# A change to a kernel

A Trainium2 kernel in raw Bass. Each change is traced through the code before it is run; then its result is given, and at the end why.

## The inputs

From the reference program:

~~~python
kernel_name = 'mk_vit_tower_cls_d2_tok_img2048_r4_3a06da'
~~~

The reference program's inputs, by name, type and shape:

~~~text
x: float32 [32, 64, 64, 2]
cls_tok: float32 [1, 1, 512]
L0_tok_A: float32 [64, 64, 64, 2]
L0_tok_B: float32 [64, 64, 2]
L0_tok_log_dt: float32 [64, 1]
L0_attn_norm_w: float32 [512]
L0_attn_in_proj_w: float32 [2048, 512]
L0_attn_conv_w: float32 [1024, 1, 4]
L0_attn_conv_b: float32 [1024]
L0_attn_x_proj_w: float32 [33, 1024]
L0_attn_dt_w: float32 [1024, 1]
L0_attn_dt_b: float32 [1024]
L0_attn_A_log: float32 [1024, 16]
L0_attn_D_param: float32 [1024]
L0_attn_out_proj_w: float32 [512, 1024]
L0_ffn_router_w: float32 [32, 512]
L0_ffn_gate_w: float32 [32, 192, 512]
L0_ffn_up_w: float32 [32, 192, 512]
L0_ffn_down_w: float32 [32, 512, 192]
L1_attn_W_qkv: float32 [1536, 512]
L1_attn_W_o: float32 [512, 512]
L1_ffn_weight: float32 [512, 512]
L1_ffn_bias: float32 [512]
~~~

## The kernel

This version passes the check below. Parts that the changes do not touch are left out, as marked.

~~~python
from contextlib import ExitStack
import concourse.bass as bass
from concourse import mybir
F32 = mybir.dt.float32
ALU = mybir.AluOpType
ACT = mybir.ActivationFunctionType
AX = mybir.AxisListType
P = 128
HEADS = 64
NS = 64
BATCH = 32
TOK = HEADS + 1
# ... lines 13 to 21 left out
HN = NS
def ssm_kernels(nc, hT, ident, A_cols, A_left, B_in, C_in, log_dt, cls_tok, slots_d, after):
    used = []
    with ExitStack() as ctx:
        def sb(name, shape):
            return ctx.enter_context(nc.sbuf_tensor("a_" + name, shape, F32))
        def sem(name):
            used.append(nc.alloc_semaphore(name="a_" + name))
# ... lines 30 to 51 left out
        bank = [ctx.enter_context(nc.psum_tensor(f"a_bank{u}", [P, 2, 512], F32)) for u in range(UN)]
        small_in, dt_ready, setup, cleared, c_in = map(
            sem, ("small_in", "dt_ready", "setup", "cleared", "c_in"))
        raw_in = [sem(f"raw_in{u}") for u in range(UN)]
        summed, sums_t, maxed, spread_t, alpha, scaled = map(
            sem, ("summed", "sums_t", "maxed", "spread_t", "alpha", "scaled"))
        mm_done, left_ready, made, right_ready, y_ready, h_ready = map(
            sem, ("mm_done", "left_ready", "made", "right_ready", "y_ready", "h_ready"))
        b_ready, tr_done, u_ready, v_top, v_ready, bc_ready, l_ready, k_ready = map(
            sem, ("b_ready", "tr_done", "u_ready", "v_top", "v_ready", "bc_ready", "l_ready", "k_ready"))
# ... lines 62 to 98 left out
        def _(pe):
            pe.wait_ge(setup, 2)
            def sums(g, u):
                pe.wait_ge(summed, after_round(g + 1, u, 6))
                pe.transpose(bank[u][0:2 * NH, 1, 0:P], rs[u][:, :], ident[:, :]).then_inc(sums_t, 1)
# ... lines 104 to 125 left out
            def turn(src, u):
                for h in range(u * NH, (u + 1) * NH):
                    mm = pe.transpose(out(u)[0:HN, h % NH, :], src[:, h, 0:HN], ident[:, :])
                mm.then_inc(tr_done, 1)
            def step(g, u, s):
                m = 1 << s
                if s == 0:
                    pe.wait_ge(u_ready, after_round(g + 1, u, 2))
# ... lines 134 to 187 left out
        def _(act):
            act.wait_ge(small_in, 48)
            act.activation(dth[:, :], dth[:, :], ACT.Exp).then_inc(dt_ready, 1)
            hv = hT[:, :, :].rearrange("p j (c t) -> p j c t", t=TOK)
            for g in range(GROUPS):
# ... lines 193 to 196 left out
                for u in range(UN):
                    act.wait_ge(tr_done, after_round(g * STEPS + 1, u))
                    act.activation(U[0:HN, hs(u), 0:HN], out(u)[0:HN, :, 0:HN], ACT.Copy).then_inc(u_ready, 1)
                    act.activation(U[HN:P, hs(u), 0:HN], out(u)[0:HN, :, HN:P], ACT.Copy, scale=-1.0).then_inc(u_ready, 1)
# ... lines 201 to 215 left out
        def _(dve):
# ... lines 217 to 221 left out
            dve.wait_ge(dt_ready, 1)
# ... lines 223 to 228 left out
            def heads(ap, n=NH):
                return ap.unsqueeze(1).broadcast_to([ap.shape[0], n, ap.shape[1]])
            eye = ident[:, 0:HN]
            def prepare(g, u, step):
# ... lines 233 to 235 left out
                if step == 0:
                    dve.wait_ge(raw_in[u], g * 32 + 32)
                    dve.tensor_tensor(at.rearrange("p h (s n) -> p h s n", s=2), at.rearrange("p h (s n) -> p h s n", s=2),
                                      coefV[:, here, :].unsqueeze(3).broadcast_to([P, NH, 2, HN]), ALU.mult).then_inc(summed, 1)
                    dve.tensor_tensor(m, m, coefM[:, here].unsqueeze(2).broadcast_to([P, NH, HN]), ALU.mult).then_inc(summed, 1)
                elif step == 1:
                    dve.wait_ge(summed, base * 6 + 2)
                    dve.tensor_tensor(at, at, heads(ident[:, :]), ALU.add).then_inc(summed, 1)
                    dve.tensor_tensor(m, m, heads(eye), ALU.add).then_inc(summed, 1)
                elif step == 2:
# ... lines 246 to 248 left out
                elif step == 3:
# ... lines 250 to 254 left out
                    dve.tensor_scalar(dg[u][:, :], ident[0:2 * NH, 0:2 * NH], top[u][:, 0:1], None, ALU.mult).then_inc(maxed, 1)
                elif step == 4:
# ... lines 257 to 262 left out
                else:
                    dve.wait_ge(alpha, base * 3 + 3)
                    spread = al[u][:, :].unsqueeze(2).broadcast_to([P, NH, HN])
# ... lines 266 to 270 left out
            def residual(g, u):
                dve.wait_ge(mm_done, after_round(g * MMS + 1, u))
                dve.tensor_tensor(N[:, hs(u), HN:2 * HN], heads(eye), out(u)[:, :, HN:P], ALU.subtract).then_inc(made, 1)
                dve.wait_ge(made, after_round(3 * g + 1, u))
                right_of(N, u, HN, right_ready)
# ... lines 276 to 281 left out
            def start_cayley(g, u):
                dve.wait_ge(y_ready, after_round((g + 1) * (NIT - 1), u))
                dve.scalar_tensor_tensor(out=V[:, hs(u), 0:HN], in0=N[:, hs(u), 0:HN], scalar=2.0, in1=heads(eye),
                                         op0=ALU.mult, op1=ALU.subtract).then_inc(made, 1)
# ... lines 286 to 314 left out
            dve.tensor_copy(hv[:, :, :, 0], cls[:, :].unsqueeze(2).broadcast_to([P, FT, BATCH])).then_inc(setup, 1)
            dve.memset(zero[:, :, :], 0.0).then_inc(setup, 1)
            dve.wait_ge(setup, 11)
            for g in range(GROUPS):
                for u in range(UN):
                    residual(g, u)
# ... lines 321 to 365 left out
ET = DI // P
# ... lines 367 to 370 left out
MB = 2
MT = MB * TOK
MG = BATCH // MB
PIECES = ((0, 1, 2), (3, 4, 5), (6, 7))
# ... lines 375 to 382 stand in the diff
        def sb(name, shape):
            return ctx.enter_context(nc.sbuf_tensor("m_" + name, shape, F32))
        self.w_in = sb("w_in", [P, FT, 2 * DI])
# ... lines 386 to 394 left out
        self.loaded = ctx.enter_context(nc.semaphore("m_weights"))
# ... lines 396 to 401 left out
def mamba(nc, hT, ident, mean_w, xs_d, w):
    HN = ST // 2
    NU = ET * 2
    NB = 4
    UNIT = HN * MT
    with ExitStack() as ctx:
        def sb(name, shape):
            return ctx.enter_context(nc.sbuf_tensor("m_" + name, shape, F32))
        def sem(name):
            return ctx.enter_context(nc.semaphore("m_" + name))
# ... lines 412 to 420 left out
        scale = sb("scale", [P, 2, MT])
        eps = sb("eps", [P, 2])
        xc = [sb(f"xc{i}", [P, ET, MT]) for i in range(2)]
        zs = [sb(f"zs{i}", [P, ET, MT]) for i in range(2)]
        dt = [sb(f"dt{i}", [P, ET, MT]) for i in range(2)]
        y = [sb(f"y{i}", [P, ET, MT]) for i in range(2)]
        ex = sb("ex", [P, ET, MT])
        e1 = sb("e1", [P, ET, MT])
        lp = sb("lp", [P, ET, MT])
        xs = sb("xs", [XP, MT])
        BC = [sb(f"BC{i}", [P, 2 * ST, MT]) for i in range(2)]
        dA = [sb(f"dA{i}", [P, HN, MT]) for i in range(NB)]
        hs = [sb(f"hs{i}", [P, HN, MT]) for i in range(NB)]
        own = ctx.enter_context(nc.psum_tensor("m_own", [P, 3, 512], F32))
        py = [ctx.enter_context(nc.psum_tensor(f"m_py{i}", [P, 512], F32)) for i in range(2)]
        pw = [ctx.enter_context(nc.psum_tensor(f"m_pw{i}", [P, 512], F32)) for i in range(3)]
        flat = own[:, :, :].rearrange("p a c -> p (a c)")
        bu = flat[:, 0:UNIT]
        du = [flat[:, UNIT + i * MT:UNIT + (i + 1) * MT] for i in range(3)]
        A_exp, zeros_set, pick_set, skip_set, scaled = map(sem, ("A_exp", "zeros_set", "pick_set", "skip_set", "scaled"))
        mean_done, dev_ready, sq_ready, var_done, var_ready, ln_ready, scale_ready, xg_ready, n_ready, n_added = map(
            sem, ("mean_done", "dev_ready", "sq_ready", "var_done", "var_ready", "ln_ready", "scale_ready", "xg_ready", "n_ready", "n_added"))
        in_done, tap0, conv_ready, taps = map(sem, ("in_done", "tap0", "conv_ready", "taps"))
        u_ready, z_ready, xs_done, xs_ready, xs_out, BC_in, s_done = map(
            sem, ("u_ready", "z_ready", "xs_done", "xs_ready", "xs_out", "BC_in", "s_done"))
        x_ready, ln_steps, log_steps, dt_ready, du_ready = map(
            sem, ("x_ready", "ln_steps", "log_steps", "dt_ready", "du_ready"))
        dA_ready, bu_ready, scanned, prod_ready, summed = map(sem, ("dA_ready", "bu_ready", "scanned", "prod_ready", "summed"))
        y_ready, out_done, h_ready = map(sem, ("y_ready", "out_done", "h_ready"))
        block = ctx.enter_context(nc.Block())
        def images(ap):
            return ap.rearrange("p (b t) -> p b t", t=TOK)
        def rows(ap, n):
            return ap.rearrange("p (j t) -> p j t", t=MT)[:, 0:n, :]
        @block.sync
        def _(sp):
            def inputs(q, b, used):
# ... lines 458 to 462 left out
                if used is not None:
                    sp.wait_ge(prod_ready, used * NU)
# ... lines 465 to 468 left out
            with sp.Fori(0, MG // 2 - 1) as i:
# ... lines 470 to 472 left out
        def _(pe):
            def mean(q, bank):
                for k in range(FT):
                    mm = pe.matmul(py[bank][:, MT:2 * MT], mean_w[:, :], hT[:, k, bass.ds(q * MT, MT)], start=(k == 0), stop=(k == FT - 1))
                mm.then_inc(mean_done, 1)
            def var(q, bank):
                pe.wait_ge(sq_ready, q + 1)
                for k in range(FT):
                    mm = pe.matmul(py[bank][:, MT:2 * MT], mean_w[:, :], sq[:, k, :], start=(k == 0), stop=(k == FT - 1))
                mm.then_inc(var_done, 1)
            def in_piece(q, b, side, j, first=False):
                if side == 1:
                    pe.wait_ge(conv_ready, q * ET + PIECES[j][-1] + 1)
                elif j == 0:
# ... lines 487 to 490 left out
                elif not first:
                    if j == 1:
                        pe.wait_ge(x_ready, q * ET)
# ... lines 494 to 500 left out
            def x_proj(q, b):
                pe.wait_ge(u_ready, q + 1)
                pe.wait_ge(z_ready, q * NP + 1)
                for k in range(ET):
                    mm = pe.matmul(pw[0][0:XP, 0:MT], w_x[:, k, :], xc[b][:, k, :], start=(k == 0), stop=(k == ET - 1))
# ... lines 506 to 510 left out
            def out_tiles(g, b, part, last=False):
# ... lines 512 to 517 left out
                elif not last:
                    pe.wait_ge(xs_ready, g + 3)
                for at, m in enumerate((0, 1, 2) if part == 0 else (3,)):
                    for k in range(ET):
                        mm = pe.matmul(pw[2 - 2 * part][:, at * MT:(at + 1) * MT], w_out[:, k, m * P:(m + 1) * P], y[b][:, k, :],
                                       start=(k == 0), stop=(k == ET - 1))
                mm.then_inc(out_done, 1)
            def turn(g, b, first=False, last=False, more=True):
                for u in range(NU):
                    k, half = divmod(u, 2)
                    if half == 0:
                        if k >= 2 or not first:
                            pe.wait_ge(y_ready, g * ET + k - 1)
                        if more and k == MEAN_OF:
                            mean(g + 2, k % 2)
                        if more and k == VAR_OF:
                            var(g + 2, k % 2)
                        pe.matmul(py[k % 2][:, 0:MT], skip[:, k, :], xc[b][:, k, :], start=True, stop=False)
                    pe.wait_ge(prod_ready, g * NU + u + 1)
                    for n in range(HN):
                        mm = pe.matmul(py[k % 2][:, 0:MT], ident[:, :], hs[u % NB][:, n, :],
                                       start=False, stop=(half == 1 and n == HN - 1))
                    mm.then_inc(summed, 1)
                    if not last:
                        if more and IN_AT <= u < IN_AT + NP:
                            in_piece(g + 2, b, 0, u - IN_AT)
                        if GATE_AT <= u < GATE_AT + NP:
                            in_piece(g + 1, 1 - b, 1, u - GATE_AT)
                        if u == XPROJ_AT:
                            x_proj(g + 1, 1 - b)
                        if u == SPREAD_AT:
                            spread_step(g + 1)
                    if not first and OUT_AT <= u < OUT_AT + 2:
                        out_tiles(g - 1, 1 - b, u - OUT_AT, last)
# ... lines 552 to 561 left out
            spread_step(0)
            pe.wait_ge(dev_ready, 2)
            var(1, 1)
            for j in range(NP):
                in_piece(1, 1, 0, j)
            pe.wait_ge(skip_set, ET)
            pe.wait_ge(var_ready, 2)
            turn(0, 0, first=True)
            with pe.Fori(0, MG // 2 - 2) as i:
                turn(i * 2 + 1, 1)
                turn(i * 2 + 2, 0)
            turn(MG - 3, 1)
            turn(MG - 2, 0, more=False)
            turn(MG - 1, 1, last=True, more=False)
            for part in range(2):
                out_tiles(MG - 1, 1, part, last=True)
        @block.scalar
        def _(act):
# ... lines 580 to 596 left out
            def tap_piece(q, b, j):
                act.wait_ge(in_done, q * 2 * NP + j + 1)
                for at, e in enumerate(PIECES[j]):
                    act.activation(xc[b][:, e, :], pw[j][:, at * MT:(at + 1) * MT], ACT.Identity, bias=conv_b[:, e:e + 1],
                                   scale=conv_w[:, e, KC - 1:KC]).then_inc(tap0, 1)
            def silus(q, b):
                act.wait_ge(conv_ready, (q + 1) * ET)
                act.activation(xc[b][:, :, :], xc[b][:, :, :], ACT.Silu).then_inc(u_ready, 1)
# ... lines 605 to 608 left out
                                   ACT.Silu).then_inc(z_ready, 1)
            def take_xs(q, first=False):
                if not first:
                    act.wait_ge(xs_out, q * 16)
                    act.wait_ge(s_done, q)
                act.wait_ge(xs_done, q + 1)
                act.activation(xs[:, :], pw[0][0:XP, 0:MT], ACT.Copy).then_inc(xs_ready, 1)
            def steps(q, b, first=False):
                act.wait_ge(s_done, q + 1)
                for e in range(ET):
                    act.activation(dt[b][:, e, :], pw[1][:, 0:MT], ACT.Identity, bias=dt_b[:, e:e + 1],
# ... lines 620 to 626 stand in the diff
                act.wait_ge(ln_steps, q * 5 + 2)
                act.activation(e1[:, :, :], ex[:, :, :], ACT.Identity, bias=1.0).then_inc(ln_steps, 1)
                act.activation(dt[b][:, :, :], dt[b][:, :, :], ACT.Relu).then_inc(ln_steps, 1)
# ... lines 630 to 638 stand in the diff
                        act.wait_ge(scanned, g * NU + u - NB + 1)
                    for n in range(HN):
                        at = k * ST + half * HN + n
                        act.activation(images(dA[u % NB][:, n, :])[:, :, 1:TOK], images(dt[b][:, k, :])[:, :, 1:TOK],
                                       ACT.Exp, scale=A[:, at:at + 1]).then_inc(dA_ready, 1)
                    if not last:
                        if TAP_AT <= u < TAP_AT + NP:
                            if u == TAP_AT and not first:
                                act.wait_ge(summed, g * NU)
                            tap_piece(g + 1, 1 - b, u - TAP_AT)
                        if u == SILU_AT:
                            silus(g + 1, 1 - b)
                        if u == TAKE_AT:
                            take_xs(g + 1)
                        if u == STEP_AT:
                            steps(g + 1, 1 - b)
                            if more:
                                log_var(g + 2)
                                root(g + 2)
            square(0, first=True)
            act.activation(A[:, :], A[:, :], ACT.Exp).then_inc(A_exp, 1)
            for k in range(FT // 2, FT):
                act.activation(w_in[:, k, :], w_in[:, k, :], ACT.Identity, scale=norm_w[:, k:k + 1]).then_inc(scaled, 1)
            log_var(0, first=True)
            root(0)
            for j in range(NP):
                tap_piece(0, 0, j)
            silus(0, 0)
            square(1)
            take_xs(0, first=True)
            log_var(1)
            root(1)
            steps(0, 0, first=True)
            turn(0, 0, first=True)
            with act.Fori(0, MG // 2 - 2) as i:
                turn(i * 2 + 1, 1)
                turn(i * 2 + 2, 0)
            turn(MG - 3, 1)
            turn(MG - 2, 0, more=False)
            turn(MG - 1, 1, last=True, more=False)
        @block.gpsimd
        def _(pool):
            unit = one[:, :].unsqueeze(2).broadcast_to([P, ET, MT])
# ... lines 682 to 685 left out
            def residual(q, step):
                if step == 0:
                    pool.wait_ge(scale_ready, q + 1)
                    pool.tensor_tensor(sq[:, :, :], dev[:, :, :], scale[:, 0, :].unsqueeze(1).broadcast_to([P, FT, MT]),
                                       ALU.mult).then_inc(n_ready, 1)
                else:
                    here = hT[:, :, bass.ds(q * MT, MT)]
                    pool.wait_ge(n_ready, q + 1)
                    pool.tensor_tensor(here, here, sq[:, :, :], ALU.add).then_inc(n_added, 1)
            def log_step(q, b, step):
                if step == 0:
                    pool.wait_ge(ln_steps, q * 5 + 5)
                    pool.tensor_tensor(e1[:, :, :], e1[:, :, :], unit, ALU.subtract).then_inc(log_steps, 1)
                elif step == 1:
                    pool.wait_ge(log_steps, q * 3 + 1)
                    pool.tensor_tensor(e1[:, :, :], ex[:, :, :], e1[:, :, :], ALU.subtract).then_inc(log_steps, 1)
                elif step == 2:
                    pool.wait_ge(log_steps, q * 3 + 2)
# ... lines 704 to 734 stand in the diff
            dve.memset(eps[:, 0:1], EPS).then_inc(zeros_set, 1)
            dve.memset(eps[:, 1:2], EPS * EPS).then_inc(zeros_set, 1)
            for i in range(NB):
                dve.memset(dA[i][:, :, :].rearrange("p n (b t) -> p n b t", t=TOK)[:, :, :, 0], 0.0).then_inc(zeros_set, 1)
            def deviations(q, bank, first=False):
# ... lines 740 to 743 left out
                dve.tensor_tensor(dev[:, :, :], hT[:, :, bass.ds(q * MT, MT)], py[bank][:, MT:2 * MT].unsqueeze(1).broadcast_to([P, FT, MT]),
                                  ALU.subtract).then_inc(dev_ready, 1)
            def take_var(q, bank, first=False):
# ... lines 747 to 749 left out
                dve.tensor_copy(variance[:, :], py[bank][:, MT:2 * MT]).then_inc(var_ready, 1)
            def scale_x(q, b):
                dve.wait_ge(scale_ready, q + 1)
                dve.tensor_tensor(xg[b][:, :, :], dev[:, :, :], scale[:, 1, :].unsqueeze(1).broadcast_to([P, FT, MT]),
                                  ALU.mult).then_inc(xg_ready, 1)
            def conv_piece(q, b, j):
# ... lines 756 to 758 left out
                for s in range(1, KC):
                    for at, e in enumerate(PIECES[j]):
                        to = images(xc[b][:, e, :])[:, :, s:TOK]
                        if s > 1:
                            dve.wait_ge(taps, done + n * (s - 2) + at + 1)
                        dve.scalar_tensor_tensor(out=to, in0=images(pw[j][:, at * MT:(at + 1) * MT])[:, :, 0:TOK - s],
# ... lines 765 to 772 stand in the diff
                dve.wait_ge(summed, g * NU + 2 * k + 2)
                if norm and k == MEAN_OF:
                    deviations(g + 2, k % 2)
                if norm and k == VAR_OF:
                    take_var(g + 2, k % 2)
                dve.tensor_tensor(y[b][:, k, :], py[k % 2][:, 0:MT], zs[b][:, k, :], ALU.mult).then_inc(y_ready, 1)
            def add_tiles(g, part):
                dve.wait_ge(out_done, g * 2 + part + 1)
# ... lines 781 to 785 left out
            def turn(g, b, first=False, last=False, more=True):
                for u in range(NU):
                    k, half = divmod(u, 2)
                    if u == 0:
                        dve.wait_ge(BC_in, (g + 1) * 16)
                    dve.wait_ge(du_ready, g * ET + k + 1)
                    if u > 0 or not first:
                        dve.wait_ge(scanned, g * NU + u)
                    dve.tensor_tensor(bu.rearrange("p (n t) -> p n t", t=MT), BC[b][:, half * HN:(half + 1) * HN, :],
                                      du[k % 3].unsqueeze(1).broadcast_to([P, HN, MT]), ALU.mult).then_inc(bu_ready, 1)
                    if half == 0:
                        if k >= 2:
                            finish_y(g, b, k - 2, more)
                        elif not first:
                            finish_y(g - 1, 1 - b, ET - 2 + k)
                    dve.wait_ge(bu_ready, g * NU + u + 1)
                    dve.wait_ge(dA_ready, (g * NU + u + 1) * HN)
                    if u >= NB or not first:
                        dve.wait_ge(summed, g * NU + u - NB + 1)
# ... lines 805 to 815 stand in the diff
                    if not last:
                        if CONV_AT <= u < CONV_AT + NP:
                            conv_piece(g + 1, 1 - b, u - CONV_AT)
                    if not first and ADD_AT <= u < ADD_AT + 2:
                        add_tiles(g - 1, u - ADD_AT)
# ... lines 821 to 829 left out
                conv_piece(0, 0, j)
            deviations(1, 1)
            take_var(1, 1)
            for k in range(ET):
                dve.tensor_scalar(skip[:, k, :], ident[:, :], Dp[:, k:k + 1], None, ALU.mult).then_inc(skip_set, 1)
            scale_x(1, 1)
            step_input(0, 0, 0)
            turn(0, 0, first=True)
            with dve.Fori(0, MG // 2 - 2) as i:
                turn(i * 2 + 1, 1)
                turn(i * 2 + 2, 0)
            turn(MG - 3, 1)
            turn(MG - 2, 0, more=False)
            turn(MG - 1, 1, last=True, more=False)
            for k in range(ET - 2, ET):
                finish_y(MG - 1, 1, k)
            for part in range(2):
                add_tiles(MG - 1, part)
E = 32
TOPK = 4
I = 192
# ... lines 851 to 858 left out
def route(nc, hT, ident, mean_w, router_d, tri_d, iota_e_d, iota_j_d, first_d, x_tok, weight, slot, tile_end, tile_slot, tile_need, pairs):
    with ExitStack() as ctx:
        def sb(name, shape, dt=F32):
            return ctx.enter_context(nc.sbuf_tensor("r_" + name, shape, dt))
        def pb(name):
            return ctx.enter_context(nc.psum_tensor("r_" + name, [P, 512], F32))
        def sem(name):
            return ctx.enter_context(nc.semaphore("r_" + name))
# ... lines 867 to 871 left out
        first = sb("first", [P, E, NT])
# ... lines 873 to 897 left out
        loaded, mean_done, dev_ready, sq_ready, var_done, sd_ready, rstd_ready, x_ready = map(
            sem, ("loaded", "mean_done", "dev_ready", "sq_ready", "var_done", "sd_ready", "rstd_ready", "x_ready"))
        lg_done, lg_ready, tr_done, tr_ready, eps_set = map(sem, ("lg_done", "lg_ready", "tr_done", "tr_ready", "eps_set"))
        step, exp_ready, count_done = map(sem, ("step", "exp_ready", "count_done"))
# ... lines 902 to 908 left out
        def _(pe):
# ... lines 910 to 914 left out
            def chunk(c, b, more=True):
# ... lines 916 to 921 left out
                pe.wait_ge(x_ready, c + 1)
# ... lines 923 to 928 left out
                for q in range(4):
                    pe.wait_ge(tr_ready, c * 4 + q + 1)
                    for k in range(FT):
                        mm = pe.transpose(bt[q][0:TT, k * P:(k + 1) * P], xl[b][:, k, q * TT:(q + 1) * TT], ident[:, :])
# ... lines 933 to 941 left out
            for half in range(2):
                pe.matmul(bt[half][0:TT, 0:HALF], tri[:, :], flat[:, half * HALF:(half + 1) * HALF], start=True, stop=True)
            for half in range(2):
                mm = pe.matmul(bt[2 + half][:, 0:HALF], ones[:, :], flat[:, half * HALF:(half + 1) * HALF], start=True, stop=True)
            mm.then_inc(count_done, 1)
        @block.scalar
        def _(act):
# ... lines 949 to 953 left out
            def chunk(c, b, more=True):
# ... lines 955 to 958 left out
                for q in range(4):
                    act.wait_ge(tr_done, c * 4 + q + 1)
                    act.activation(x_tok[:, bass.ds(c * 4 + q, 1), :], bt[q][0:TT, :].unsqueeze(1), ACT.Copy).then_inc(tr_ready, 1)
# ... lines 962 to 969 left out
        def _(dve):
# ... lines 971 to 973 left out
            def deviations(c, b, first=False):
# ... lines 975 to 977 left out
                dve.tensor_tensor(xl[b][:, :, :], hT[:, :, bass.ds(c * CT, CT)], bm[:, 0:CT].unsqueeze(1).broadcast_to([P, FT, CT]),
                                  ALU.subtract).then_inc(dev_ready, 1)
            def chunk(c, b, more=True):
# ... lines 981 to 983 left out
                dve.tensor_tensor(xl[b][:, :, :], xl[b][:, :, :], rstd[:, :].unsqueeze(1).broadcast_to([P, FT, CT]),
                                  ALU.mult).then_inc(x_ready, 1)
# ... lines 986 to 1004 left out
            dve.tensor_tensor(weight[:, :, :], best[:, :, 0:TOPK], best[:, :, 0:1].broadcast_to([TT, NT, TOPK]),
                              ALU.subtract).then_inc(step, 1)
            dve.wait_ge(step, 2)
            for k in range(TOPK):
                dve.tensor_tensor(hot[:, :, k, :], iota_e[:, :].unsqueeze(1).broadcast_to([TT, NT, E]),
                                  whichf[:, :, k:k + 1].broadcast_to([TT, NT, E]), ALU.is_equal).then_inc(rstd_ready, 1)
# ... lines 1011 to 1020 left out
            for half in range(2):
                dve.tensor_copy(total[:, :, half * (NT // 2):(half + 1) * (NT // 2)],
                                bt[2 + half][:, 0:HALF].rearrange("p (n e) -> p e n", e=E)).then_inc(step, 1)
# ... lines 1024 to 1033 left out
            dve.tensor_tensor_scan(ends[:, :], first[:, 0, 1:2].broadcast_to([P, E]), tiles[:, :], 0.0, ALU.mult, ALU.add).then_inc(step, 1)
            dve.wait_ge(step, 13)
            dve.tensor_copy(tile_end[:, :], ends[0:1, :]).then_inc(step, 1)
            dve.tensor_tensor(base[:, :], ends[:, :], tiles[:, :], ALU.subtract).then_inc(step, 1)
            dve.tensor_tensor(upto[:, :, :], upto[:, :, :], total[:, :, :], ALU.subtract).then_inc(step, 1)
# ... lines 1039 to 1041 left out
            dve.tensor_tensor(offs[:, :, :], upto[0:TT, :, :], base[0:TT, :].unsqueeze(2).broadcast_to([TT, E, NT]), ALU.add).then_inc(step, 1)
            dve.wait_ge(step, 18)
            for half in range(2):
                n = slice(half * (NT // 2), (half + 1) * (NT // 2))
                dve.tensor_tensor(pos[:, n, :], offs[:, :, n].rearrange("p e n -> p n e"),
                                  bt[half][0:TT, 0:HALF].rearrange("p (n e) -> p n e", e=E), ALU.add).then_inc(step, 1)
# ... lines 1048 to 1054 left out
            dve.tensor_tensor(cmp[:, :, :], ends[:, :].unsqueeze(1).broadcast_to([P, SLOTS, E]),
                              iota_j[:, :].unsqueeze(2).broadcast_to([P, SLOTS, E]), ALU.is_le).then_inc(step, 1)
# ... lines 1057 to 1071 left out
def experts(nc, ident, x_tok, slot, tile_end, tile_slot, tile_need, pairs, w_gu_d, w_d0_d, w_d1_d, slots_d):
    I2 = I - P
    with ExitStack() as ctx:
        def sb(name, shape):
            return ctx.enter_context(nc.sbuf_tensor("e_" + name, shape, F32))
        def pb(name):
            return ctx.enter_context(nc.psum_tensor("e_" + name, [P, 512], F32))
        def sem(name):
            return ctx.enter_context(nc.semaphore("e_" + name))
# ... lines 1081 to 1092 left out
        scattered, w_loaded = sem("scattered"), sem("w_loaded")
        x_in = [sem(f"x_in{i}") for i in range(2)]
        y_out = [sem(f"y_out{i}") for i in range(2)]
        x_turned, xT_ready, gu_done, silu_ready, h_ready, h_turned, hT_ready, y_done, y_ready = map(
            sem, ("x_turned", "xT_ready", "gu_done", "silu_ready", "h_ready", "h_turned", "hT_ready", "y_done", "y_ready"))
# ... lines 1098 to 1130 left out
        def _(pe):
# ... lines 1132 to 1147 left out
            def turn_h(j, r):
                pe.wait_ge(h_ready, j + 1)
                pe.transpose(pH[r][:, 0:P], h[r][:, 0:P], ident[:, :])
                pe.transpose(pH[r][0:I2, P:2 * P], h[r][:, P:I], ident[:, :]).then_inc(h_turned, 1)
# ... lines 1152 to 1232 left out
def combine_attention_and_linear(nc, hT, ident, mean_w, weight, slot, y_d, w_qk_d, w_v_d, w_o_d, w_f_d, bias_d, cos_d, sin_d, out_d):
# ... lines 1234 to 1237 left out
    UNITS = (range(0, 6), range(6, 11), range(11, 16))
    UH = len(UNITS[0])
    NU = len(UNITS)
# ... lines 1241 to 1244 left out
    with ExitStack() as ctx:
        def sb(name, shape):
            return ctx.enter_context(nc.sbuf_tensor("t_" + name, shape, F32))
        def sem(name):
            return ctx.enter_context(nc.semaphore("t_" + name))
# ... lines 1250 to 1272 left out
        S = [sb(f"S{i}", [TOK, AH, TOK]) for i in range(2)]
# ... lines 1274 to 1284 left out
        qk_in, v_in, rest_in, eps_set, mask_set, wt = map(sem, ("qk_in", "v_in", "rest_in", "eps_set", "mask_set", "wt"))
        hs_ready, mean_done, dev_ready, sq_ready, qs_ready, var_done, sd_ready, rstd_ready, ln_ready = (
            [sem(f"{what}{i}") for i in range(2)]
            for what in ("hs_ready", "mean_done", "dev_ready", "sq_ready", "qs_ready", "var_done", "sd_ready", "rstd_ready", "ln_ready"))
        parts, pairs_sq = sem("parts"), sem("pairs_sq")
        qk_done, qk_ready, vt_done, vt_ready, v_done, v_ready, rot_steps, sin_ready, rope_ready = map(
            sem, ("qk_done", "qk_ready", "vt_done", "vt_ready", "v_done", "v_ready", "rot_steps", "sin_ready", "rope_ready"))
        rows_done = sem("rows_done")
        s_done, s_ready, top_ready, sub_ready, exp_ready, den_steps, p_ready = map(
            sem, ("s_done", "s_ready", "top_ready", "sub_ready", "exp_ready", "den_steps", "p_ready"))
        pt_done, pt_ready, y_done, y_ready, o_done, h_ready, f_done, out_ready, stored = map(
            sem, ("pt_done", "pt_ready", "y_done", "y_ready", "o_done", "h_ready", "f_done", "out_ready", "stored"))
        got_in = [sem(f"got_in{i}") for i in range(3 * TOPK)]
        taken, turned, added = map(sem, ("taken", "turned", "added"))
# ... lines 1299 to 1318 left out
        def _(pool):
# ... lines 1320 to 1337 left out
            def subtract(g, b):
                pool.wait_ge(top_ready, g * GB + b + 1)
                pool.tensor_tensor(S[b % 2][:, :, :], S[b % 2][:, :, :],
                                   top[b % 2][:, :].unsqueeze(2).broadcast_to([TOK, AH, TOK]), ALU.subtract).then_inc(sub_ready, 1)
# ... lines 1342 to 1359 left out
            def turn(g, first=False, last=False):
                later = batch_of(g + 3)
                if not first:
                    add_tiles(1, g - 1)
                subtract(g, 1)
                if not first:
                    add_squares(1, g - 1)
                for c in later[:1]:
                    gather(c)
                subtract(g, 2)
                for c in later[1:2]:
                    gather(c)
                if batch_of(g + 2):
                    add_tiles(0, g + 2)
                for c in later[2:]:
                    gather(c)
                subtract(g, 3)
                if not last:
                    times_sin(g + 1)
                    if batch_of(g + 2):
                        add_squares(0, g + 2)
                    subtract(g + 1, 0)
# ... lines 1382 to 1392 left out
        def _(pe):
# ... lines 1394 to 1438 left out
            def values_of(q):
                pe.wait_ge(vt_ready, q * FT + FT)
                for b in range(GB):
                    if b >= 2:
                        pe.wait_ge(v_ready, q * GB + b - 1)
                    elif q:
                        pe.wait_ge(pt_ready, NU * q * GB)
# ... lines 1446 to 1469 left out
            def values(g, b):
# ... lines 1471 to 1483 left out
                for u, unit in enumerate(UNITS):
                    pe.wait_ge(pt_ready, n * NU + u + 1)
# ... lines 1486 to 1491 left out
            def turn(g, first=False, last=False):
# ... lines 1493 to 1605 left out
        def _(act):
# ... lines 1607 to 1647 left out
            def turn(g, first=False, last=False):
                q = g + 1
                if not last:
                    take_qk(q, 0)
                    take_qk(q, 1)
                exps(g, 1)
                if not last:
                    take_qk(q, 2)
                if not first:
                    square(1, g - 1)
                if not last:
                    take_qk(q, 3)
                take_image(g, 0)
                if not first:
                    root(1, g - 1)
                take_image(g, 1)
                exps(g, 2)
                if not last:
                    take_qk(q, 4)
                    take_qk(q, 5)
                exps(g, 3)
                if not last:
                    take_qk(q, 6)
                    take_qk(q, 7)
                take_image(g, 2)
                if not last:
                    take_columns(q)
                take_image(g, 3)
                if not last:
                    take_v(q)
                if batch_of(g + 2):
                    square(0, g + 2)
                if not last:
                    exps(q, 0)
                if batch_of(g + 2):
                    root(0, g + 2)
# ... lines 1684 to 1697 left out
        def _(dve):
# ... lines 1699 to 1702 left out
            def ternary():
# ... lines 1704 to 1714 left out
                dve.tensor_tensor(w_t[:, :, :], w_t[:, :, :], w_f[:, :, :], ALU.subtract).then_inc(wt, 1)
# ... lines 1716 to 1733 left out
            def deviations(n, q):
# ... lines 1735 to 1737 left out
                dve.tensor_tensor(xl[n][:, :, :], hT[:, :, q * GT:(q + 1) * GT],
                                  pR[MEAN_BANK[n]][:, 0:GT].unsqueeze(1).broadcast_to([P, FT, GT]), ALU.subtract).then_inc(dev_ready[n], 1)
# ... lines 1740 to 1758 left out
            def open_scores(g, b):
                n = g * GB + b + 1
                dve.wait_ge(s_done, n)
                if n > 2:
                    dve.wait_ge(pt_done, NU * (n - 2))
# ... lines 1764 to 1772 left out
            def close_scores(g, b):
# ... lines 1774 to 1780 left out
                dve.tensor_tensor(s, s, den[b % 2][:, :].unsqueeze(2).broadcast_to([TOK, AH, TOK]), ALU.mult).then_inc(p_ready, 1)
# ... lines 1782 to 1791 left out
            def turn(g, first=False, last=False):
                batch, later = batch_of(g + 2), batch_of(g + 3)
                if batch:
                    add_sum(batch[0], SUM_BANK[0])
                open_scores(g, 1)
                if not first:
                    deviations(1, g - 1)
                else:
                    weighted_sum(batch[1])
                close_scores(g, 0)
                if first:
                    weighted_sum(batch[2])
                close_scores(g, 1)
                open_scores(g, 2)
                if not first:
                    normalize(1, g - 1)
                for c, bank in zip(batch[1:], SUM_BANK[1:]):
                    add_sum(c, bank)
                if not first:
                    result(g - 1, 0)
                    result(g - 1, 1)
                close_scores(g, 2)
                if not first:
                    result(g - 1, 2)
                    result(g - 1, 3)
                open_scores(g, 3)
                if first:
                    ternary()
                close_scores(g, 3)
                if not last:
                    rotate(g + 1)
                for c in later[:2]:
                    weighted_sum(c)
                if not last:
                    end_rotation(g + 1)
                if batch:
                    deviations(0, g + 2)
                for c in later[2:]:
                    weighted_sum(c)
                if not last:
                    open_scores(g + 1, 0)
                for m in range(FT):
                    add_attention(g, m)
                if batch:
                    normalize(0, g + 2)
# ... lines 1837 to 1863 left out
def constants(nc, ident, mean_w):
    with ExitStack() as ctx:
# ... lines 1866 to 1868 left out
        def _(pool):
            pool.memset(mean_w[:, :], 1.0 / D)
            pool.memset(ident[:, :], 0.0).then_inc(zeroed, 1)
# ... lines 1872 to 1874 left out
def tower(nc, a, out):
    I32 = mybir.dt.int32
    with ExitStack() as ctx:
        def sb(name, shape, dt=F32):
            return ctx.enter_context(nc.sbuf_tensor(name, shape, dt))
# ... lines 1880 to 1882 left out
        ident = sb("ident", [P, P])
# ... lines 1884 to 1892 left out
        with ExitStack() as after_moe:
            weight = after_moe.enter_context(nc.sbuf_tensor("weight", [TT, NT, TOPK], F32))
            slot = after_moe.enter_context(nc.sbuf_tensor("slot", [TT, NT, TOPK], mybir.dt.uint32))
            with ExitStack() as moe:
                def msb(name, shape, dt=F32):
                    return moe.enter_context(nc.sbuf_tensor(name, shape, dt))
# ... lines 1899 to 1940 left out
        "first": np.tile((np.arange(NT) != 0).astype(np.float32), (P, E, 1)),
# ... lines 1942 to 1957 left out
~~~

## The check

Each version is built for the chip and then run in the instruction-level simulator with its race detector on. The run must end, and the outputs must be finite and agree with the reference within bounds. A version can fail by a data race, a semaphore race, a deadlock, NaN or inf, wrong values, a read of memory that it has not written, or a refusal by the build. The simulator fills memory that was never written with NaN and refuses most reads of bytes that still belong to an earlier tile.

## Change 1, to the kernel above

~~~diff
--- before.py
+++ after.py
@@ -375,8 +375,8 @@
 NP = len(PIECES)
 GATE_AT, XPROJ_AT, SPREAD_AT, OUT_AT, IN_AT = 2, 5, 6, 7, 13
 TAP_AT, SILU_AT, TAKE_AT, STEP_AT = 5, 9, 11, 12
-LOG_AT = 9
-MEAN_OF, VAR_OF, SQUARE_AT, RESID_AT, SCALE_AT = 0, 2, 8, 13, 13
+LOG_AT = (11, 12, 12, 13)
+MEAN_OF, VAR_OF, SQUARE_AT, RESID_AT, SCALE_AT = 0, 2, 8, 1, 13
 CONV_AT, ADD_AT = 3, 11
 class MambaWeights:
     def __init__(self, nc, ctx):
@@ -620,7 +620,7 @@
                                    scale=dt_w[:, e:e + 1]).then_inc(x_ready, 1)
                 act.wait_ge(x_ready, (q + 1) * ET)
                 if not first:
-                    act.wait_ge(dt_ready, q)
+                    act.wait_ge(dt_ready, q * 2)
                 act.activation(ex[:, :, :], dt[b][:, :, :], ACT.Abs).then_inc(ln_steps, 1)
                 act.wait_ge(ln_steps, q * 5 + 1)
                 act.activation(ex[:, :, :], ex[:, :, :], ACT.Exp, scale=-1.0).then_inc(ln_steps, 1)
@@ -630,9 +630,10 @@
                 act.wait_ge(ln_steps, q * 5 + 3)
                 act.activation(lp[:, :, :], e1[:, :, :], ACT.Ln).then_inc(ln_steps, 1)
             def turn(g, b, first=False, last=False, more=True):
-                act.wait_ge(dt_ready, g + 1)
                 for u in range(NU):
                     k, half = divmod(u, 2)
+                    if u == 0 or u == 2:
+                        act.wait_ge(dt_ready, g * 2 + 1 + k)
                     if more and u == SQUARE_AT:
                         square(g + 2)
                     if u >= NB or not first:
@@ -704,31 +705,34 @@
                     pool.tensor_tensor(lp[:, :, :], lp[:, :, :], e1[:, :, :], ALU.add).then_inc(log_steps, 1)
                 else:
                     pool.wait_ge(log_steps, q * 3 + 3)
-                    pool.tensor_tensor(dt[b][:, :, :], dt[b][:, :, :], lp[:, :, :], ALU.add).then_inc(dt_ready, 1)
-            def turn(g, b, last=False, more=True):
+                    for lo, hi in ((0, 1), (1, ET)):
+                        pool.tensor_tensor(dt[b][:, lo:hi, :], dt[b][:, lo:hi, :], lp[:, lo:hi, :], ALU.add).then_inc(dt_ready, 1)
+            def turn(g, b, first=False, last=False):
                 pool.wait_ge(BC_in, (g + 1) * 16)
                 for u in range(NU):
                     half = u % 2
                     pool.wait_ge(scanned, g * NU + u + 1)
                     pool.tensor_tensor(hs[u % NB][:, :, :], hs[u % NB][:, :, :],
                                        BC[b][:, ST + half * HN:ST + (half + 1) * HN, :], ALU.mult).then_inc(prod_ready, 1)
-                    if not last and LOG_AT <= u < LOG_AT + 4:
-                        log_step(g + 1, 1 - b, u - LOG_AT)
-                    if more and RESID_AT <= u < RESID_AT + 2:
-                        residual(g + 2, u - RESID_AT)
+                    if not last:
+                        for step in range(4):
+                            if u == LOG_AT[step]:
+                                log_step(g + 1, 1 - b, step)
+                    if not first and not last and RESID_AT <= u < RESID_AT + 2:
+                        residual(g + 1, u - RESID_AT)
             pool.wait_ge(pick_set, 3)
             for q in range(2):
                 for step in range(2):
                     residual(q, step)
             for step in range(4):
                 log_step(0, 0, step)
-            turn(0, 0)
+            turn(0, 0, first=True)
             with pool.Fori(0, MG // 2 - 2) as i:
                 turn(i * 2 + 1, 1)
                 turn(i * 2 + 2, 0)
             turn(MG - 3, 1)
-            turn(MG - 2, 0, more=False)
-            turn(MG - 1, 1, last=True, more=False)
+            turn(MG - 2, 0)
+            turn(MG - 1, 1, last=True)
         @block.vector
         def _(dve):
             dve.sem_inc(h_ready, 4)
@@ -765,8 +769,9 @@
                                                  scalar=conv_w[:, e, KC - 1 - s:KC - s], in1=to,
                                                  op0=ALU.mult, op1=ALU.add).then_inc(conv_ready if s == KC - 1 else taps, 1)
             def step_input(g, b, k):
+                if k < 2:
+                    dve.wait_ge(dt_ready, g * 2 + 1 + k)
                 if k == 0:
-                    dve.wait_ge(dt_ready, g + 1)
                     dve.wait_ge(u_ready, g + 1)
                 dve.tensor_tensor(du[k % 3], dt[b][:, k, :], xc[b][:, k, :], ALU.mult).then_inc(du_ready, 1)
             def finish_y(g, b, k, norm=False):
@@ -805,11 +810,12 @@
                     dve.tensor_tensor_scan(hs[u % NB][:, :, :].rearrange("p n t -> p (n t)"),
                                            dA[u % NB][:, :, :].rearrange("p n t -> p (n t)"), bu, 0.0,
                                            ALU.mult, ALU.add).then_inc(scanned, 1)
-                    if half == 0:
-                        if k < ET - 1:
-                            step_input(g, b, k + 1)
-                        elif not last:
-                            step_input(g + 1, 1 - b, 0)
+                    if u == 0:
+                        step_input(g, b, 1)
+                    if half == 0 and k + 2 < ET:
+                        step_input(g, b, k + 2)
+                    if u == NU - 1 and not last:
+                        step_input(g + 1, 1 - b, 0)
                     if more and u == SCALE_AT:
                         dve.wait_ge(in_done, (g + 1) * 2 * NP)
                         scale_x(g + 2, b)
~~~

### Trace

1. Hunks in order.
 - Constants: `LOG_AT` becomes the tuple (11, 12, 12, 13); `RESID_AT` goes from 13 to 1.
 - Act `steps`: the wait on `dt_ready` becomes `q * 2`.
 - Act `turn`: the wait `g + 1` becomes `g * 2 + 1 + k` at u 0 and u 2.
 - Pool `log_step` step 3: one add over dt[b] becomes two, over e 0:1 and 1:ET, each raising `dt_ready`.
 - Pool `turn`: log steps move; `residual(g + 2)` at u 13, 14 becomes `residual(g + 1)` at u 1, 2 in turns neither first nor last (sq, dev, scale, hT, `n_ready`, `n_added`). The calls change their flags.
 - DVE `step_input`: waits on `dt_ready` for k 0 and 1.
 - DVE `turn`: the du product runs two k ahead over the three slots du[k % 3]; the next turn's k = 0 moves to u 15.

2. Counts. `PIECES` ends at 7, so ET = 8 and NU = 16. BATCH 32 over MB 2 gives MG = 16. The loop has 6 trips, g = 1..12, then turns 13, 14 and 15.

3. `dt_ready` values. Tile q raises it to 2q+1 (e = 0 landed), then 2q+2 (e = 1..7 landed). Both adds are on Pool. GPSIMD completion needs all eight cores, and each core takes its queue in order, so the second add cannot complete before the first. Can a wait for 2q+1 be met by the wrong increment? The previous tile stops at 2q, so only the first add meets it.

4. Readers of dt. Act at u 0 and 1 reads `dt[b][:, k, :]` with k = 0 under 2g+1; at u 2 it waits for 2g+2, which covers k 1..7. In turn 0 these are 1 and 2, in turn 7 15 and 16, in turn 15 31 and 32. While Pool writes e 1..7, Act and DVE touch only e 0, which are disjoint bytes. DVE k = 0 waits 2g+1, k = 1 waits 2g+2, and k = 2 follows on the same queue. Covered.

5. Reuse of ex, e1, lp. `steps(q)` waits `dt_ready` ≥ 2q, which is the second add of tile q-1, the last reader of lp. steps(1) waits 2. Taken alone the value q would have been too weak; Act's u 2 wait for 2g+2 in turn g covers this reuse as well.

6. Reuse of dt[1-b]. `steps(g+1)` runs at Act u 12 of turn g, behind `scanned` ≥ 16g+9. The last DVE reader of that buffer, `step_input(g-1, ·, 7)`, now runs at u 10 of turn g-1, before the scans counted there. Act's own reads, a turn old, are covered by the `dA_ready` waits of the scans counted there. No overwrite in flight.

7. du slots, by hand. At u 0: k = 1 into slot 1 and k = 2 into slot 2. At u 2: k = 3 into slot 0. At u 10: k = 7 into slot 1. At u 15: the next k = 0 into slot 0.
 - Slot 0 at u 2 was read for k = 0 at u 0 and 1; before this write DVE has passed `dve.wait_ge(bu_ready, g * NU + u + 1)` with u = 2, so both reads finished.
 - Slot 1 at u 0 was last read by k = 7 at u 15 of the previous turn; the same wait with u = 0 needs 16g+1, past that read.
 - Slot 0 at u 15 was last read by k = 6 at u 13.
 Each read still waits `du_ready` ≥ 8g+k+1, and the products are issued in k order on a FIFO engine. At u = 0 the first wait needs 8g+1, supplied at the previous u 15 or by the prologue's `step_input(0, 0, 0)`. Every k 0..7 is issued once per turn: 1 at u 0, 2..7 at even u, 0 from before. In turn 15 `not last` stops the extra one.

8. Does the two-step lead stop DVE? At u 0 it waits 2g+2. Pool's second add comes immediately after the first at u 13 of turn g-1, needing nothing from DVE turn g. At u 15 DVE waits 2(g+1)+1, given by Pool u 13, which needs `scanned` 16g+14: scans already issued.

9. Later log steps. Pool u 11 waits `ln_steps` 5q+5 from Act u 12. Act reaches u 12 with `scanned` ≥ 16g+9, and `steps` needs `s_done` from PE's u 6 and `dt_ready` 2q from the previous tile. PE u 6 needs `prod_ready` 16g+7, which Pool raised before u 11. take_xs at Act u 11 needs `scanned` 16g+8. No edge returns to Pool u ≥ 11. Steps 1 and 2 share u 12 but keep their `log_steps` waits.

10. Residual coverage. Prologue: q 0 and 1. Turn 0 is `first`, so none. Turn 1 does q 2, a middle turn 7 does q 8, turn 14 does q 15, turn 15 none. Every q 0..15 once, and `n_ready`/`n_added` still count q+1. `add_tiles(q, …)` is in turn q+1 (q 15 after turn 15), after turn q-1.

11. Residual hazards. Residual(g+1) reads dev and scale and writes sq at u 1 of turn g. `deviations(g + 2)` overwrites dev at DVE u 4, `square(g + 2)` overwrites sq at Act u 8, and `root(g + 2)` comes at u 12. The chain via `summed` ≥ 16g+2 only reaches the product at Pool u 1, issued ahead of the residual, so it does not order the dev read. Is there a direct wait? The heads of `deviations`, `square` and `root` are left out. The prologue constrains them: `deviations(1, 1)` and `square(1)` run without `first`, while Pool's residual(0) reads dev and uses sq, and the printed prologue has no other order. The passing kernel therefore must hold them off inside those functions (for `root`, likely in `log_var` just before it), by a count in q. The moved residual raises the same counts, g+2 by the end of u 2. The exact lines cannot be quoted.

12. Can such waits cycle? DVE u 4 would wait for Pool u 1, which needs `scanned` 16g+2 and `scale_ready` g+2. Root(g+1) raised the latter at Act u 12 of turn g-1, before any dA of turn g. Act u 8 would wait for Pool u 2, needing `scanned` 16g+3. Turn 0 needs only counts of 2, from the prologue. No cycle.

13. sq the other way: residual(g+1) overwrites sq after `scale_ready` g+2, which follows var(g+1)'s matmuls. For scale, `scale_x(g+1)` and the residual only read it.

14. Operands: the sliced adds are SBUF on Pool; du remains DVE's PSUM output from SBUF inputs. No allocation changes.

15. Weighing: no printed line breaks. The riskiest access is residual(g+1)'s read of dev at Pool u 1 against `deviations(g + 2)` at DVE u 4; its closing wait is unseen but required by the prologue. For du, the `bu_ready` wait closes the reuse. The forecast is a pass, with a residual chance of a race on dev or sq.

Verdict before the run: it passes the check (chance of passing: 86 in 100).

### Result

The version passed the check.

## Why change 1 passed

A near version failed with a data race:

~~~text
PsumBankConflict: PSUM bank conflict (core 0): PE WRITE(m_own) and the earlier DVE WRITE(m_own) both use PSUM bank 2, partitions 0-31, and nothing orders them: the earlier instruction is DVE instruction #611 and engine PE is only synchronized with DVE instructions through #610.
Prior Instruction I-7622 : DVE TensorTensor wait:S[m_du_ready]>=1 out=[dt.float32@m_own_set:[[1536, 128], [1, 1040]]] in=[dt.float32@m_BC0_set:[[4160, 128], [1, 1040]], dt.float32@m_own_set+1040:[[1536, 128], [0, 8], [1, 130]]] op=AluOpType.mult  update:S[m_bu_ready]++1
[cut]
~~~

From that version to this one (the hunks that bear on the fault; 14 others are left out):

~~~diff
--- before.py
+++ after.py
@@ -524,14 +523,7 @@
                                        start=(k == 0), stop=(k == ET - 1))
                 mm.then_inc(out_done, 1)
-            def step_input(q, k):
-                pe.wait_ge(dx_ready, q * 2 + (1 if k == 0 else 2))
-                pe.matmul(du[k % 4], ident[:, :], dx[:, k, :], start=True, stop=True).then_inc(du_ready, 1)
             def turn(g, b, first=False, last=False, more=True):
                 for u in range(NU):
                     k, half = divmod(u, 2)
-                    if half == 0 and k + 2 < ET:
-                        step_input(g, k + 2)
-                    if not last and u in (DX_AT, DX_AT + 2):
-                        step_input(g + 1, (u - DX_AT) // 2)
                     if half == 0:
                         if k >= 2 or not first:
@@ -575,6 +567,4 @@
             pe.wait_ge(skip_set, ET)
             pe.wait_ge(var_ready, 2)
-            for k in range(2):
-                step_input(0, k)
             turn(0, 0, first=True)
             with pe.Fori(0, MG // 2 - 2) as i:
@@ -791,4 +769,10 @@
                                                  scalar=conv_w[:, e, KC - 1 - s:KC - s], in1=to,
                                                  op0=ALU.mult, op1=ALU.add).then_inc(conv_ready if s == KC - 1 else taps, 1)
+            def step_input(g, b, k):
+                if k < 2:
+                    dve.wait_ge(dt_ready, g * 2 + 1 + k)
+                if k == 0:
+                    dve.wait_ge(u_ready, g + 1)
+                dve.tensor_tensor(du[k % 3], dt[b][:, k, :], xc[b][:, k, :], ALU.mult).then_inc(du_ready, 1)
             def finish_y(g, b, k, norm=False):
                 dve.wait_ge(summed, g * NU + 2 * k + 2)
@@ -827,4 +811,10 @@
                                            dA[u % NB][:, :, :].rearrange("p n t -> p (n t)"), bu, 0.0,
                                            ALU.mult, ALU.add).then_inc(scanned, 1)
+                    if u == 0:
+                        step_input(g, b, 1)
+                    if half == 0 and k + 2 < ET:
+                        step_input(g, b, k + 2)
+                    if u == NU - 1 and not last:
+                        step_input(g + 1, 1 - b, 0)
                     if more and u == SCALE_AT:
                         dve.wait_ge(in_done, (g + 1) * 2 * NP)
@@ -850,4 +840,5 @@
                 dve.tensor_scalar(skip[:, k, :], ident[:, :], Dp[:, k:k + 1], None, ALU.mult).then_inc(skip_set, 1)
             scale_x(1, 1)
+            step_input(0, 0, 0)
             turn(0, 0, first=True)
             with dve.Fori(0, MG // 2 - 2) as i:
~~~

The riskiest place is the run-ahead write of du beside bu. The message's write of 1040 columns gives UNIT = 1040 and MT = 130. bu is columns 0:1040 of `own`, so its last 16 columns fall in bank 2 (1024 to 1535), where the three du slots (1040 to 1430) also sit. Disjoint columns do not help: the Trainium skill's PSUM page says two engines must be kept apart by bank × 32-partition quadrant, not by address.

The near version made du with `pe.matmul(du[k % 4], ident[:, :], dx[:, k, :]`, whose only wait inside `step_input` is on `dx_ready`; the `skip_set` and `var_ready` waits printed before it in the prologue do not cover the bu product. The message shows the result: a PE write to `m_own` in bank 2 against I-7622, DVE instruction #611, which is the bu product waiting for `m_du_ready` >= 1. PE was synchronized only through #610. The PE instruction is cut from the message; likely it is the k = 1 or k = 2 matmul.

This version writes du with `dve.tensor_tensor(du[k % 3], dt[b][:, k, :], xc[b][:, k, :], ALU.mult)`. In the printed code bu, du and the scan that reads bu all belong to DVE, so no second engine enters that bank. Slot reuse is held by `dve.wait_ge(bu_ready, g * NU + u + 1)`, which stands before each run-ahead write.

On a chip. No chip run of this version is shown, and a pass in the simulator leaves that open.

The trace in hindsight. The forecast was right. Steps 7 and 14 decide it: step 7 closes slot reuse by count (slot 0 at u 2 after k = 0, slot 1 at u 0 after k = 7, slot 0 at u 15 after k = 6), and step 14 keeps du on DVE. Neither names the bank 2 sharing with bu, which the near message turns on.



Steps 11 and 12 rest on left-out heads of `deviations`, `square`, `log_var` and `root`; "must hold them off" is an inference from the prologue. Step 9 rests on the unprinted `spread_step` for `s_done`. The pass settles, for the checker, the doubt over dev, sq and scale and the doubt about a cycle; which lines order them stays unseen.

To carry over. When a change moves or advances writes to a PSUM slice, work out which 2 KiB bank each neighbouring slice reaches and which engine writes it. Disjoint columns of one bank need a wait between two engines in one 32-partition quadrant, while writes kept on DVE, as here, need no wait for the bank, only those for the same bytes, such as the `scanned`, slot-reuse and `du_ready` waits.
